# A change to a kernel

A Trainium2 kernel in Tile for eight cores. Each change is traced through the code before it is run; then its result is given, and at the end why.

## The inputs

From the reference program:

~~~python
kernel_name = 'mk_xattn_ffn_d1_seqx_r4_7411a9'
~~~

The reference program's inputs, by name, type and shape, before any split over the cores:

~~~text
x: bfloat16 [2, 512, 256]
ctx_1024: bfloat16 [2, 1024, 256]
L0_xattn_cos: bfloat16 [1024, 32]
L0_xattn_sin: bfloat16 [1024, 32]
L0_xattn_ln_lat_g: bfloat16 [256]
L0_xattn_ln_lat_b: bfloat16 [256]
L0_xattn_ln_ctx_g: bfloat16 [256]
L0_xattn_ln_ctx_b: bfloat16 [256]
L0_xattn_Wq: bfloat16 [256, 1024]
L0_xattn_Wkv: bfloat16 [256, 2048]
L0_xattn_Wo: bfloat16 [1024, 256]
L0_xattn_bo: bfloat16 [256]
L0_ffn_wg: bfloat16 [256, 8]
L0_ffn_W: bfloat16 [8, 256, 256]
L0_ffn_b: bfloat16 [8, 256]
~~~

## The kernel

This version passes the check below.

~~~python
import numpy as np
import concourse.bass as bass
from concourse import mybir
from concourse.masks import make_identity
BF = mybir.dt.bfloat16
F32 = mybir.dt.float32
U32 = mybir.dt.uint32
AF = mybir.ActivationFunctionType
OP = mybir.AluOpType
ET = mybir.EngineType
HD = 64
D = 256
EPS = 1e-5
SHIFT = -60.0
E_HI = float(np.exp(np.float64(11.0 + SHIFT)))
E_LO = float(np.exp(np.float64(-11.0 + SHIFT)))
SCALE = 0.125
NE = 8
CAP = 128.0
GROUPS = [list(range(8))]
ALL = ("core_a", "core_b", "hbm")
def input_shard_spec():
    return {
        "x": ("core_a", ("core_b", "hbm"), None),
        "ctx_1024": ("core_a", ("core_b", "hbm"), None),
        "L0_xattn_Wq": (None, ALL),
    }
def kernel(tc, ins, outs):
    nc = tc.nc
    v, s, g, t, sy = nc.vector, nc.scalar, nc.gpsimd, nc.tensor, nc.sync
    out = outs[0]
    Wkv = ins["L0_xattn_Wkv"]
    with tc.sbuf_pool(name="c", bufs=1) as cp, tc.sbuf_pool(name="w", bufs=2) as wp, \
            tc.psum_pool(name="ps", bufs=1) as pp:
        def big(name):
            return pp.tile([128, 1024], F32, name=name, tag="big", bufs=3)
        def bigb(name):
            return pp.tile([128, 2048], BF, name=name, tag="big", bufs=3)
        def one(name, dt=F32):
            return pp.tile([128, 512 if dt == F32 else 1024], dt, name=name, tag="one", bufs=2)
        x_sb = cp.tile([128, D], BF, name="x_sb")
        ctx_sb = cp.tile([128, 2, D], BF, name="ctx_sb")
        wk_sb = cp.tile([128, 2, 128], BF, name="wk_sb")
        wv_sb = cp.tile([128, 2, 128], BF, name="wv_sb")
        wq_sb = cp.tile([128, 2, 128], BF, name="wq_sb")
        cs_sb = cp.tile([128, 2, 4, 2, 32], BF, name="cs_sb")
        gbr = [cp.tile([4, 128], BF, name=f"gbr{i}") for i in range(2)]
        wo_sb = cp.tile([128, 8, D], BF, name="wo_sb")
        we_sb = [cp.tile([128, 4, 2, D], BF, name=f"we_sb{i}") for i in range(2)]
        weT = cp.tile([128, 2, NE * D], BF, name="weT")
        wg_sb = cp.tile([128, 2, NE], BF, name="wg_sb")
        bo_sb = cp.tile([1, D], BF, name="bo_sb")
        be_sb = cp.tile([1, NE * D], BF, name="be_sb")
        for i, nm in enumerate(("L0_xattn_ln_lat_g", "L0_xattn_ln_lat_b", "L0_xattn_ln_ctx_g", "L0_xattn_ln_ctx_b")):
            j = 2 * (i % 2)
            g.dma_start(out=gbr[i // 2][j:j + 2, :], in_=ins[nm][:].rearrange("(k p) -> k p", p=128))
        pid = sy.partition_id()
        s.dma_start(out=x_sb[:], in_=ins["x"][0, :, :])
        s.dma_start(out=ctx_sb[:], in_=ins["ctx_1024"][0, :, :].rearrange("(p t) d -> p t d", t=2))
        s.preload_act_table_set("natural_log_exp_and_others")
        for a, nm in enumerate(("L0_xattn_cos", "L0_xattn_sin")):
            s.dma_start(out=cs_sb[:, a], in_=ins[nm][:, :].rearrange("(g p t) c -> p g t c", g=4, t=2))
        wkv_v = Wkv[:, :].rearrange("(k p) c -> p k c", p=128)
        sy.dma_start(out=wk_sb[:], in_=wkv_v[:, :, bass.ds(pid * 128, 128)])
        sy.dma_start(out=wq_sb[:], in_=ins["L0_xattn_Wq"][:, :].rearrange("(k p) c -> p k c", p=128))
        sy.dma_start(out=wv_sb[:], in_=wkv_v[:, :, bass.ds(pid * 128 + 1024, 128)])
        we_v = ins["L0_ffn_W"][:, :, :].rearrange("e (q p) h -> p e q h", p=128)
        for e in range(4):
            sy.dma_start(out=we_sb[0][:, e], in_=we_v[:, e])
        sy.dma_start(out=wg_sb[:], in_=ins["L0_ffn_wg"][:, :].rearrange("(k p) e -> p k e", p=128))
        sy.dma_start(out=bo_sb[:], in_=ins["L0_xattn_bo"][:].rearrange("(o d) -> o d", o=1))
        sy.dma_start(out=be_sb[:], in_=ins["L0_ffn_b"][:, :].rearrange("(o e) d -> o (e d)", o=1))
        def late_loads():
            sy.dma_start(out=wo_sb[:], in_=ins["L0_xattn_Wo"][:, :].rearrange("(k p) d -> p k d", p=128))
            sy.dma_start(out=we_sb[1][:], in_=we_v[:, 4:8])
        ident = cp.tile([128, 128], BF, name="ident")
        ones_row = cp.tile([1, 128], BF, name="ones_row")
        eps_c = cp.tile([128, 2], F32, name="eps_c")
        va = [cp.tile([128, 8, 2, HD + 1], BF, name=f"va{b}") for b in range(2)]
        zw = cp.tile([128, 512], BF, name="zw")
        wsw = cp.tile([128, 2, 2, HD], BF, name="wsw")
        csx = cp.tile([128, 2, 2, 4, 4, 32], BF, name="csx")
        cT = [cp.tile([128, 2, 512], BF, name=f"cT{i}") for i in range(2)]
        iota_e = cp.tile([128, NE], F32, name="iota_e")
        Lm = cp.tile([128, 128], BF, name="Lm")
        pmt = cp.tile([128, 16, 128], BF, name="pmt")
        pm = cp.tile([128, 8, 128], BF, name="pm")
        st = cp.tile([128, 3, 6], F32, name="st")
        mv = cp.tile([128, 3, 2], F32, name="mv")
        lnv = cp.tile([128, 3], F32, name="lnv")
        rs = cp.tile([128, 3], F32, name="rs")
        xn = cp.tile([128, 1, D], BF, name="xn")
        ctxn = cp.tile([128, 2, D], BF, name="ctxn")
        xTl = cp.tile([128, 2, 2, 64], BF, name="xTl")
        cTl = [cp.tile([128, 2, 128], BF, name=f"cTl{i}") for i in range(2)]
        xall = [cp.tile([128, 8, 2, 64], BF, name=f"xall{i}") for i in range(2)]
        call = [cp.tile([128, 8, 2, 128], BF, name=f"call{i}") for i in range(2)]
        gbf = [cp.tile([128, 4], F32, name=f"gbf{i}") for i in range(2)]
        qT = [cp.tile([128, 2, 256], BF, name=f"qT{n}") for n in range(2)]
        kT = [[cp.tile([128, 512], BF, name=f"kT{b}{i}") for i in range(2)] for b in range(2)]
        on = [[cp.tile([128, 2, 2, HD], BF, name=f"on{b}{n}") for n in range(2)] for b in range(2)]
        ot = cp.tile([128, 8, 2, 64], BF, name="ot")
        rcv = cp.tile([128, 8, 2, 64], BF, name="rcv")
        oh_all = cp.tile([128, 8, NE], BF, name="oh_all")
        ohb = cp.tile([128, NE], BF, name="ohb")
        fin = cp.tile([128, D], BF, name="fin")
        fin_all = [cp.tile([32, 8, D], BF, name=f"fin_all{b}") for b in range(4)]
        def warm(ps, n):
            for _ in range(n):
                t.matmul(ps, zw[:, 0:128], zw[:], start=True, stop=True)
        def rstd(lo, hi, scale, col):
            s.activation(lnv[:, lo:hi], mv[:, lo:hi, 1], AF.Ln, scale=scale, bias=eps_c[:, col:col + 1])
            s.activation(rs[:, lo:hi], lnv[:, lo:hi], AF.Exp, scale=-0.5)
        def norm(dst, src, i):
            v.tensor_scalar(dst, src, mv[:, i, 0:1], rs[:, i:i + 1], op0=OP.subtract, op1=OP.mult)
        def aff(dst, src, gi, k):
            v.tensor_scalar(dst, src, gbf[gi][:, k:k + 1], gbf[gi][:, 2 + k:3 + k], op0=OP.mult, op1=OP.add)
        def load_gb(gi):
            gps = one("gps", BF)
            t.transpose(gps[:, 0:4], gbr[gi][:], ident[0:4, 0:4])
            v.tensor_copy(gbf[gi][:], gps[:, 0:4])
        def cs_build(eng, a, i):
            src = cs_sb[:, a, :, i].unsqueeze(2).to_broadcast([128, 4, 4, 32])
            if eng is s:
                s.copy(csx[:, i, a], src)
            else:
                eng.tensor_copy(csx[:, i, a], src)
        def cs_transp(i):
            cps = bigb("cps")
            for a in range(2):
                for j in range(4):
                    c = a * 512 + j * 128
                    t.transpose(cps[:, c:c + 128], csx[:, i, a, j].rearrange("p r c -> p (r c)"), ident[:])
            return cps
        def transp(tp, c0, src):
            for k in range(2):
                t.transpose(tp[:, c0 + k * 128:c0 + (k + 1) * 128], src[:, k * 128:(k + 1) * 128], ident[:])
        def we_transp(q, tp):
            for k in range(2):
                for e in range(2):
                    for fq in range(2):
                        c = k * 512 + e * 256 + fq * 128
                        ee = 2 * q + e
                        t.transpose(tp[:, c:c + 128], we_sb[ee // 4][:, ee % 4, fq, k * 128:(k + 1) * 128], ident[:])
        def we_evac(eng, q, tp):
            dst, src = weT[:, :, q * 512:(q + 1) * 512], tp[:, 0:1024].rearrange("p (k n) -> p k n", k=2)
            if eng is s:
                s.copy(dst, src)
            else:
                v.tensor_copy(dst, src)
        def kpair(name):
            kk = big(name)
            return [kk[:, 0:512], kk[:, 512:1024]]
        def mm_k(b, i, kk, g0=0, g1=4):
            n = (g1 - g0) * 128
            for w in range(2):
                for k in range(2):
                    lhs = wk_sb[:, k] if w == 0 else wsw[:, k].rearrange("p h c -> p (h c)")
                    t.matmul(kk[w][:, 0:n], lhs, call[i][:, b * 4 + g0:b * 4 + g1, k], start=k == 0, stop=k == 1)
        def ev_k(b, i, kk, eng, g0=0, g1=4):
            n = (g1 - g0) * 128
            sl = slice(g0 * 128, g1 * 128)
            t1 = wp.tile([128, 2, 512], BF, name="kt1", bufs=2)
            for w in range(2):
                v.tensor_tensor(t1[:, w, 0:n], kk[w][:, 0:n], cT[i][:, w, sl], op=OP.mult)
            eng.tensor_tensor(kT[b][i][:, sl], t1[:, 0, 0:n], t1[:, 1, 0:n], op=OP.add)
        def mm_q(n, qq):
            for b in range(2):
                for k in range(2):
                    t.matmul(qq[:, b * 256:(b + 1) * 256], wq_sb[:, k], xall[n][:, b * 4:(b + 1) * 4, k], start=k == 0, stop=k == 1)
        def ev_q(eng, n, qq):
            dst = qT[n][:].rearrange("p b n -> p (b n)")
            if eng is s:
                s.copy(dst, qq[:, 0:512])
            else:
                v.tensor_copy(dst, qq[:, 0:512])
        def mm_v(b, i, vv):
            for gg in range(4):
                for k in range(2):
                    t.matmul(vv[:, gg * 128:(gg + 1) * 128], call[i][:, b * 4 + gg, k], wv_sb[:, k], start=k == 0, stop=k == 1)
        def ev_v(eng, b, i, vv):
            dst = va[b][:, i * 4:(i + 1) * 4, :, 0:HD]
            src = vv[:, 0:512].rearrange("p (g h c) -> p g h c", g=4, h=2)
            if eng is s:
                s.copy(dst, src)
            else:
                v.tensor_copy(dst, src)
        P = {}
        O = {}
        cnt = {}
        def qk(b, n, i, gp):
            ps = big("sps")
            for u in range(2):
                gg = gp * 2 + u
                for h in range(2):
                    c = h * 512 + u * 256
                    t.matmul(ps[:, c:c + 256], kT[b][i][h * 64:(h + 1) * 64, gg * 128:(gg + 1) * 128],
                             qT[n][h * 64:(h + 1) * 64, b], start=True, stop=True)
            p_sb = wp.tile([128, 2, 2, 256], BF, name="p_sb", bufs=10)
            s.activation(p_sb[:].rearrange("p h i n -> p (h i n)"), ps[:], AF.Exp, scale=SCALE, bias=SHIFT)
            P[b, n, i, gp] = p_sb
        def cl(key):
            v.tensor_scalar(P[key][:], P[key][:], E_HI, E_LO, op0=OP.min, op1=OP.max)
        def av(b, n, i, gp):
            if (b, n) not in O:
                O[b, n] = pp.tile([128, 4, HD + 1], F32, name="ops", tag="one", bufs=2)
                cnt[b, n] = 0
            for h in range(2):
                for u in range(2):
                    for jj in range(2):
                        cnt[b, n] += 1
                        t.matmul(O[b, n][:, jj * 2 + h], P[b, n, i, gp][:, h, u, jj * 128:(jj + 1) * 128], va[b][:, i * 4 + gp * 2 + u, h],
                                 start=cnt[b, n] == 1, stop=cnt[b, n] == 32, skip_group_check=True)
        def fin_o(b, n):
            rz = wp.tile([128, 4, 1], F32, name="rz", bufs=2)
            v.reciprocal(rz[:], O[b, n][:, :, HD:HD + 1])
            v.tensor_tensor(on[b][n][:].rearrange("p j h d -> p (j h) d"), O[b, n][:, :, 0:HD], rz[:].to_broadcast([128, 4, HD]), op=OP.mult)
        def otr(b, n, tp):
            for jj in range(2):
                t.transpose(tp[:, b * 1024 + jj * 128:b * 1024 + (jj + 1) * 128], on[b][n][:, jj].rearrange("p h d -> p (h d)"), ident[:])
            v.tensor_copy(ot[:, b * 4:(b + 1) * 4, n], tp[:, b * 1024:b * 1024 + 256].rearrange("p (s f) -> p s f", f=64))
        with tc.manual_schedule(engines={ET.PE, ET.Activation, ET.DVE, ET.Pool}):
            make_identity(nc, ident[:])
            v.memset(zw[:], 0.0)
            v.memset(ones_row[:], 1.0)
            v.memset(eps_c[:, 0:1], EPS)
            v.memset(eps_c[:, 1:2], EPS * EPS)
            for b in range(2):
                v.memset(va[b][:, :, :, HD:HD + 1], 1.0)
            shared = [xall[0][:], xall[1][:], call[0][:], call[1][:], rcv[:], oh_all[:], fin_all[0][:], fin_all[1][:], fin_all[2][:], fin_all[3][:]]
            with tc.collective(replica_groups=GROUPS, shared_outs=shared, sems=10) as cc:
                def bcast(i, dst, src):
                    cc.remote_dma_broadcast_einops(dst[:], src, remote_sem=cc.sems[i], repeat="R p k n -> S p R k n")
                    cc.wait_inc(cc.sems[i], 16, acquire=[dst[:]])
                def a2a():
                    cc.remote_dma_broadcast_einops(rcv[:], ot[:], remote_sem=cc.sems[3], rearrange="R p S n f -> S p R n f")
                    cc.wait_inc(cc.sems[3], 16, acquire=[rcv[:]])
                wu = big("wu")
                warm(wu[:, 0:512], 8)
                cs_build(g, 0, 1)
                cs_build(g, 1, 1)
                v.bn_stats(st[:, 0], x_sb[:])
                v.bn_aggr(mv[:, 0], st[:, 0])
                rstd(0, 1, 1.0 + EPS, 1)
                v.bn_stats(st[:, 1], ctx_sb[:, 0])
                v.bn_stats(st[:, 2], ctx_sb[:, 1])
                norm(xn[:, 0], x_sb[:], 0)
                v.bn_aggr(mv[:, 1], st[:, 1])
                v.bn_aggr(mv[:, 2], st[:, 2])
                rstd(1, 3, 1.0, 0)
                cs_build(s, 0, 0)
                cs_build(s, 1, 0)
                load_gb(0)
                tpx = one("tpx", BF)
                transp(tpx, 0, xn[:, 0])
                for k in range(2):
                    aff(xTl[:, :, k], tpx[:, k * 128:(k + 1) * 128].rearrange("p (u n) -> p u n", u=2), 0, k)
                bcast(0, xall[0], xTl[:, 0])
                norm(ctxn[:, 0], ctx_sb[:, 0], 1)
                load_gb(1)
                norm(ctxn[:, 1], ctx_sb[:, 1], 2)
                warm(wu[:, 0:512], 1)
                for i in range(2):
                    tpc = one("tpc", BF)
                    transp(tpc, 0, ctxn[:, i])
                    for k in range(2):
                        aff(cTl[i][:, k], tpc[:, k * 128:(k + 1) * 128], 1, k)
                    bcast(1 + i, call[i], cTl[i][:])
                bcast(8, xall[1], xTl[:, 1])
                g.tensor_copy(wsw[:, :, :, 32:64], wk_sb[:].rearrange("p k (h c) -> p k h c", h=2)[:, :, :, 0:32])
                g.tensor_scalar(wsw[:, :, :, 0:32], wk_sb[:].rearrange("p k (h c) -> p k h c", h=2)[:, :, :, 32:64], -1.0, None, op0=OP.mult)
                for i in range(2):
                    cps = cs_transp(i)
                    s.copy(cT[i][:], cps[:, 0:1024].rearrange("p (a n) -> p a n", a=2))
                for q in range(2):
                    tp = one("wtp", BF)
                    we_transp(q, tp)
                    we_evac(v, q, tp)
                g.iota(iota_e[:], pattern=[[1, NE]], base=0, channel_multiplier=0, allow_small_or_imprecise_dtypes=True)
                g.memset(Lm[:], 1.0)
                g.affine_select(out=Lm[:], in_=Lm[:], compare_op=OP.is_ge, fill=0.0, base=-1,
                                pattern=[[1, 128]], channel_multiplier=-1)
                g.memset(pmt[:, 0:8], 1.0)
                g.memset(pmt[:, 8:16], 0.0)
                order = [(0, 0, 0, 0), (0, 0, 0, 1), (1, 0, 0, 0), (1, 0, 0, 1), (0, 0, 1, 0), (0, 0, 1, 1), (1, 0, 1, 0), (1, 0, 1, 1)]
                order += [(b, 1, i, gp) for b in range(2) for i in range(2) for gp in range(2)]
                L = len(order)
                qq = big("qq0")
                mm_q(0, qq)
                ev_q(s, 0, qq)
                ka = kpair("ka")
                mm_k(0, 0, ka, 0, 2)
                kb = kpair("kb")
                mm_k(0, 0, kb, 2, 4)
                kc = [one("kc0"), one("kc1")]
                mm_k(1, 0, kc)
                kcs = cp.tile([128, 2, 512], BF, name="kcs")
                for w in range(2):
                    s.copy(kcs[:, w], kc[w][:, 0:512])
                ev_k(0, 0, ka, v, 0, 2)
                qk(*order[0])
                ev_k(0, 0, kb, v, 2, 4)
                qk(*order[1])
                kd = kpair("kd")
                mm_k(0, 1, kd)
                v.tensor_tensor(kcs[:], kcs[:], cT[0][:], op=OP.mult)
                v.tensor_tensor(kT[1][0][:], kcs[:, 0], kcs[:, 1], op=OP.add)
                ke = [one("ke0"), one("ke1")]
                mm_k(1, 1, ke)
                ev_k(0, 1, kd, v)
                v.memset(wo_sb[0:1, 0, 0:1], 0.0)
                v.memset(we_sb[1][0:1, 0, 0, 0:1], 0.0)
                late_loads()
                ev_k(1, 1, ke, v)
                def f_v(b, i, eng, pool=big):
                    vv = pool("vv")
                    mm_v(b, i, vv)
                    ev_v(eng, b, i, vv)
                def f_q():
                    qq = big("qq1")
                    mm_q(1, qq)
                    ev_q(s, 1, qq)
                def f_we(q):
                    tp = one("wtp", BF)
                    we_transp(q, tp)
                    we_evac(s, q, tp)
                ys = []
                def f_y0():
                    ys.append(big(f"y{len(ys)}"))
                    for c in range(2):
                        e = (len(ys) - 1) * 2 + c
                        t.matmul(ys[-1][:, c * 512:(c + 1) * 512], ones_row[:], be_sb[:, e * 512:(e + 1) * 512], start=True, stop=False)
                otp = {}
                def f_otr(b, n):
                    otp[b, n] = bigb("otp")
                    otr(b, n, otp[b, n])
                mid = {0: [lambda: f_v(0, 0, s)], 1: [lambda: f_v(1, 0, s)], 2: [f_q],
                       3: [lambda: f_v(0, 1, v)], 4: [lambda: f_v(1, 1, v)],
                       10: [lambda: f_otr(0, 0)], 12: [lambda: f_otr(1, 0)], 14: [f_y0]}
                post = {8: [lambda: fin_o(0, 0)], 9: [lambda: fin_o(1, 0)], 14: [lambda: fin_o(0, 1)]}
                avq = []
                for m in range(L):
                    if m + 2 < L:
                        qk(*order[m + 2])
                    for f in mid.get(m, []):
                        f()
                    cl(order[m])
                    for f in post.get(m, []):
                        f()
                    if m == 9:
                        g.tensor_copy(pm[:], pmt[:, bass.ds(8 - g.partition_id(), 8), :])
                    avq.append(order[m])
                    lag = 3 if m < 6 else (2 if m < L - 1 else 1)
                    while len(avq) >= lag:
                        av(*avq.pop(0))
                fin_o(1, 1)
                f_otr(0, 1)
                f_otr(1, 1)
                a2a()
                x1 = one("x1")
                t.matmul(x1[:, 0:D], ident[:], x_sb[:], start=True, stop=False)
                f_we(2)
                f_y0()
                f_we(3)
                for r in range(8):
                    for n in range(2):
                        t.matmul(x1[n * 64:(n + 1) * 64, 0:D], rcv[:, r, n], wo_sb[:, r], start=False, stop=False, skip_group_check=True)
                t.matmul(x1[:, 0:D], ones_row[:], bo_sb[:], start=False, stop=True)
                wu = big("wu2")
                warm(wu[:, 512:1024], 5)
                st2 = cp.tile([128, 6], F32, name="st2")
                mv2 = cp.tile([128, 2], F32, name="mv2")
                ln2 = cp.tile([128, 1], F32, name="ln2")
                rs2 = cp.tile([128, 1], F32, name="rs2")
                h_sb = cp.tile([128, D], BF, name="h_sb")
                x1s = cp.tile([128, D], F32, name="x1s")
                hT = cp.tile([128, 2, 128], BF, name="hT")
                v.bn_stats(st2[:], x1[:, 0:D])
                v.bn_aggr(mv2[:], st2[:])
                s.activation(ln2[:], mv2[:, 1:2], AF.Ln, bias=eps_c[:, 0:1])
                s.activation(rs2[:], ln2[:], AF.Exp, scale=-0.5)
                v.tensor_scalar(h_sb[:], x1[:, 0:D], mv2[:, 0:1], rs2[:], op0=OP.subtract, op1=OP.mult)
                s.copy(x1s[:], x1[:, 0:D])
                tp = one("htp", BF)
                for k in range(2):
                    t.transpose(tp[:, k * 128:(k + 1) * 128], h_sb[:, k * 128:(k + 1) * 128], ident[:])
                v.tensor_copy(hT[:].rearrange("p k n -> p (k n)"), tp[:, 0:256])
                lg = wu
                for k in range(2):
                    t.matmul(lg[:, 0:NE], hT[:, k], wg_sb[:, k], start=k == 0, stop=k == 1)
                ysb = cp.tile([128, NE * D], BF, name="ysb")
                for c in range(4):
                    for k in range(2):
                        t.matmul(ys[c // 2][:, (c % 2) * 512:(c % 2 + 1) * 512], hT[:, k], weT[:, k, c * 512:(c + 1) * 512], start=False, stop=k == 1)
                m8 = cp.tile([128, 8], F32, name="m8")
                i8 = cp.tile([128, 8], U32, name="i8")
                nm = cp.tile([128, 1], F32, name="nm")
                esum = cp.tile([128, 1], F32, name="esum")
                ej = cp.tile([128, NE], F32, name="ej")
                gate = cp.tile([128, 1], F32, name="gate")
                ohf = cp.tile([128, NE], F32, name="ohf")
                ohg = cp.tile([128, NE], F32, name="ohg")
                dg = cp.tile([128, NE, 128], BF, name="dg")
                v.max(m8[:], lg[:, 0:NE])
                v.max_index(i8[:], m8[:], lg[:, 0:NE])
                v.tensor_scalar(ohb[:], iota_e[:], i8[:, 0:1], None, op0=OP.is_equal)
                cc.remote_dma_broadcast_einops(oh_all[:], ohb[:], remote_sem=cc.sems[5], repeat="R p e -> S p R e")
                cc.wait_inc(cc.sems[5], 16, acquire=[oh_all[:]])
                def ysb_evac(eng, c):
                    sl = slice(c * 512, (c + 1) * 512)
                    src = ys[c // 2][:, (c % 2) * 512:(c % 2 + 1) * 512]
                    if eng is s:
                        s.copy(ysb[:, sl], src)
                    else:
                        v.tensor_copy(ysb[:, sl], src)
                yo = one("yo")
                loc = one("loc")
                def sel(e):
                    t.matmul(yo[:, 0:D], dg[:, e], ysb[:, e * D:(e + 1) * D], start=e == 0, stop=e == NE - 1)
                v.tensor_scalar(ohf[:], iota_e[:], i8[:, 0:1], None, op0=OP.is_equal)
                v.tensor_scalar(nm[:], m8[:, 0:1], -1.0, None, op0=OP.mult)
                ysb_evac(s, 0)
                s.activation(ej[:], lg[:, 0:NE], AF.Exp, bias=nm[:], accum_out=esum[:])
                for e in range(NE):
                    v.tensor_scalar(dg[:, e], ident[:], ohf[:, e:e + 1], None, op0=OP.mult)
                ysb_evac(s, 1)
                ysb_evac(s, 2)
                v.reciprocal(gate[:], esum[:])
                v.tensor_scalar(ohg[:], ohf[:], gate[:], None, op0=OP.mult)
                ysb_evac(v, 3)
                t.matmul(loc[:, 0:NE], Lm[:], ohb[:], start=True, stop=False)
                for e in range(4):
                    sel(e)
                for c in range(8):
                    t.matmul(loc[:, 0:NE], pm[:, c], oh_all[:, c], start=False, stop=c == 7)
                for e in range(4, 8):
                    sel(e)
                kj = cp.tile([128, NE], F32, name="kj")
                kg = cp.tile([128, 1], F32, name="kg")
                v.scalar_tensor_tensor(kj[:], loc[:, 0:NE], CAP, ohg[:], op0=OP.is_lt, op1=OP.mult, accum_out=kg[:])
                v.scalar_tensor_tensor(fin[:], yo[:, 0:D], kg[:], x1s[:], op0=OP.mult, op1=OP.add)
                fsem = [4, 6, 7, 9]
                for b in range(4):
                    cc.remote_dma_broadcast_einops(fin_all[b][:], fin[b * 32:(b + 1) * 32, :], remote_sem=cc.sems[fsem[b]], repeat="R p f -> S p R f")
                for b in range(4):
                    cc.wait_inc(cc.sems[fsem[b]], 16, acquire=[fin_all[b][:]])
        out_v = out[:, :, :].rearrange("b (j u i) f -> u i (b j) f", u=4, i=32)
        for b in range(4):
            eng = sy if b % 2 == 0 else s
            eng.dma_start(out=out_v[b], in_=fin_all[b][:])
~~~

## The check

Each version is built for the chip and then run in the instruction-level simulator with its race detector on. The run must end, and the outputs must be finite and agree with the reference within bounds. A version can fail by a data race, a semaphore race, a deadlock, NaN or inf, wrong values, a read of memory that it has not written, or a refusal by the build. The simulator fills memory that was never written with NaN and refuses most reads of bytes that still belong to an earlier tile. Tile gives a tile its slot at its first write; tiles of one tag take their slots in the order in which the code first writes them, while other ready work may be reordered; a deadlock over slots is found when the kernel is built.

## Change 1, to the kernel above

~~~diff
--- before.py
+++ after.py
@@ -51,15 +51,15 @@
         wg_sb = cp.tile([128, 2, NE], BF, name="wg_sb")
         bo_sb = cp.tile([1, D], BF, name="bo_sb")
         be_sb = cp.tile([1, NE * D], BF, name="be_sb")
-        for i, nm in enumerate(("L0_xattn_ln_lat_g", "L0_xattn_ln_lat_b", "L0_xattn_ln_ctx_g", "L0_xattn_ln_ctx_b")):
+        for i, nm in ((2, "L0_xattn_ln_ctx_g"), (3, "L0_xattn_ln_ctx_b"), (0, "L0_xattn_ln_lat_g"), (1, "L0_xattn_ln_lat_b")):
             j = 2 * (i % 2)
             g.dma_start(out=gbr[i // 2][j:j + 2, :], in_=ins[nm][:].rearrange("(k p) -> k p", p=128))
         pid = sy.partition_id()
+        s.dma_start(out=ctx_sb[:], in_=ins["ctx_1024"][0, :, :].rearrange("(p t) d -> p t d", t=2))
         s.dma_start(out=x_sb[:], in_=ins["x"][0, :, :])
-        s.dma_start(out=ctx_sb[:], in_=ins["ctx_1024"][0, :, :].rearrange("(p t) d -> p t d", t=2))
-        s.preload_act_table_set("natural_log_exp_and_others")
         for a, nm in enumerate(("L0_xattn_cos", "L0_xattn_sin")):
             s.dma_start(out=cs_sb[:, a], in_=ins[nm][:, :].rearrange("(g p t) c -> p g t c", g=4, t=2))
+        s.preload_act_table_set("natural_log_exp_and_others")
         wkv_v = Wkv[:, :].rearrange("(k p) c -> p k c", p=128)
         sy.dma_start(out=wk_sb[:], in_=wkv_v[:, :, bass.ds(pid * 128, 128)])
         sy.dma_start(out=wq_sb[:], in_=ins["L0_xattn_Wq"][:, :].rearrange("(k p) c -> p k c", p=128))
@@ -237,45 +237,50 @@
                     cc.wait_inc(cc.sems[3], 16, acquire=[rcv[:]])
                 wu = big("wu")
                 warm(wu[:, 0:512], 8)
-                cs_build(g, 0, 1)
-                cs_build(g, 1, 1)
-                v.bn_stats(st[:, 0], x_sb[:])
-                v.bn_aggr(mv[:, 0], st[:, 0])
-                rstd(0, 1, 1.0 + EPS, 1)
-                v.bn_stats(st[:, 1], ctx_sb[:, 0])
-                v.bn_stats(st[:, 2], ctx_sb[:, 1])
-                norm(xn[:, 0], x_sb[:], 0)
-                v.bn_aggr(mv[:, 1], st[:, 1])
-                v.bn_aggr(mv[:, 2], st[:, 2])
-                rstd(1, 3, 1.0, 0)
-                cs_build(s, 0, 0)
-                cs_build(s, 1, 0)
-                load_gb(0)
-                tpx = one("tpx", BF)
-                transp(tpx, 0, xn[:, 0])
-                for k in range(2):
-                    aff(xTl[:, :, k], tpx[:, k * 128:(k + 1) * 128].rearrange("p (u n) -> p u n", u=2), 0, k)
-                bcast(0, xall[0], xTl[:, 0])
-                norm(ctxn[:, 0], ctx_sb[:, 0], 1)
-                load_gb(1)
-                norm(ctxn[:, 1], ctx_sb[:, 1], 2)
-                warm(wu[:, 0:512], 1)
-                for i in range(2):
+                cs_build(g, 0, 0)
+                cs_build(g, 1, 0)
+                def ln_gather(i):
                     tpc = one("tpc", BF)
                     transp(tpc, 0, ctxn[:, i])
                     for k in range(2):
                         aff(cTl[i][:, k], tpc[:, k * 128:(k + 1) * 128], 1, k)
-                    bcast(1 + i, call[i], cTl[i][:])
+                v.bn_stats(st[:, 1], ctx_sb[:, 0])
+                v.bn_aggr(mv[:, 1], st[:, 1])
+                rstd(1, 2, 1.0, 0)
+                v.bn_stats(st[:, 2], ctx_sb[:, 1])
+                v.bn_stats(st[:, 0], x_sb[:])
+                norm(ctxn[:, 0], ctx_sb[:, 0], 1)
+                v.bn_aggr(mv[:, 0], st[:, 0])
+                v.bn_aggr(mv[:, 2], st[:, 2])
+                rstd(0, 1, 1.0 + EPS, 1)
+                rstd(2, 3, 1.0, 0)
+                load_gb(1)
+                ln_gather(0)
+                bcast(1, call[0], cTl[0][:])
+                cs_build(s, 0, 1)
+                cs_build(s, 1, 1)
+                warm(wu[:, 0:512], 1)
+                load_gb(0)
+                norm(xn[:, 0], x_sb[:], 0)
+                tpx = one("tpx", BF)
+                transp(tpx, 0, xn[:, 0])
+                norm(ctxn[:, 1], ctx_sb[:, 1], 2)
+                for k in range(2):
+                    aff(xTl[:, :, k], tpx[:, k * 128:(k + 1) * 128].rearrange("p (u n) -> p u n", u=2), 0, k)
+                bcast(0, xall[0], xTl[:, 0])
                 bcast(8, xall[1], xTl[:, 1])
+                cps0 = cs_transp(0)
+                s.copy(cT[0][:], cps0[:, 0:1024].rearrange("p (a n) -> p a n", a=2))
+                ln_gather(1)
+                bcast(2, call[1], cTl[1][:])
                 g.tensor_copy(wsw[:, :, :, 32:64], wk_sb[:].rearrange("p k (h c) -> p k h c", h=2)[:, :, :, 0:32])
                 g.tensor_scalar(wsw[:, :, :, 0:32], wk_sb[:].rearrange("p k (h c) -> p k h c", h=2)[:, :, :, 32:64], -1.0, None, op0=OP.mult)
-                for i in range(2):
-                    cps = cs_transp(i)
-                    s.copy(cT[i][:], cps[:, 0:1024].rearrange("p (a n) -> p a n", a=2))
-                for q in range(2):
-                    tp = one("wtp", BF)
-                    we_transp(q, tp)
-                    we_evac(v, q, tp)
+                warm(wu[:, 0:512], 3)
+                cps1 = cs_transp(1)
+                s.copy(cT[1][:], cps1[:, 0:1024].rearrange("p (a n) -> p a n", a=2))
+                tp = one("wtp", BF)
+                we_transp(0, tp)
+                we_evac(v, 0, tp)
                 g.iota(iota_e[:], pattern=[[1, NE]], base=0, channel_multiplier=0, allow_small_or_imprecise_dtypes=True)
                 g.memset(Lm[:], 1.0)
                 g.affine_select(out=Lm[:], in_=Lm[:], compare_op=OP.is_ge, fill=0.0, base=-1,
@@ -324,6 +329,10 @@
                     tp = one("wtp", BF)
                     we_transp(q, tp)
                     we_evac(s, q, tp)
+                def f_we1():
+                    tp = bigb("wtp1")
+                    we_transp(1, tp)
+                    we_evac(v, 1, tp)
                 ys = []
                 def f_y0():
                     ys.append(big(f"y{len(ys)}"))
@@ -336,7 +345,7 @@
                     otr(b, n, otp[b, n])
                 mid = {0: [lambda: f_v(0, 0, s)], 1: [lambda: f_v(1, 0, s)], 2: [f_q],
                        3: [lambda: f_v(0, 1, v)], 4: [lambda: f_v(1, 1, v)],
-                       10: [lambda: f_otr(0, 0)], 12: [lambda: f_otr(1, 0)], 14: [f_y0]}
+                       10: [lambda: f_otr(0, 0)], 11: [f_we1], 12: [lambda: f_otr(1, 0)], 14: [f_y0]}
                 post = {8: [lambda: fin_o(0, 0)], 9: [lambda: fin_o(1, 0)], 14: [lambda: fin_o(0, 1)]}
                 avq = []
                 for m in range(L):
~~~

### Trace

1. The diff, hunk by hunk.
 - Loads: the `gbr` DMAs on the Pool queue are reordered as (2, 3, 0, 1); `ctx_sb` is loaded before `x_sb` on the Activation queue; `preload_act_table_set` moves behind the cos and sin loads.
 - Prologue: `cs_build` on g now takes i=0 and on s takes i=1. The context LayerNorm goes first, `rstd` is split into (1,2), (0,1), (2,3), `load_gb(1)` precedes `load_gb(0)`, and the broadcasts come in the order 1, 0, 8, 2. `cps0` and `cps1` (tag "big") replace the loop; `warm(wu, 3)` is added; only `we_transp(0)` stays.
 - `f_we1` is new: a `bigb("wtp1")` tile, tag "big".
 - `mid` gains `11: [f_we1]`.

2. The `gbr` loop. `i // 2` gives 1, 1, 0, 0 and `j = 2 * (i % 2)` gives 0, 2, 0, 2. So `gbr[1]` rows 0:2 hold ctx_g, rows 2:4 ctx_b, and `gbr[0]` holds lat_g and lat_b. These are the old contents under the same indices. `load_gb(1)` transposes `gbr[1]` into `gbf[1]`, which `aff(..., 1, k)` reads; `load_gb(0)` feeds `aff(..., 0, k)`. Both calls precede their affs on PE and DVE.

3. Statistics. Column 1 of `st`, `mv`: `bn_stats(st[:,1])`, `bn_aggr(mv[:,1])`, `rstd(1,2,1.0,0)`, then `norm(ctxn[:,0],…,1)`. Column 0: `bn_stats(st[:,0], x_sb)`, `bn_aggr`, `rstd(0,1,1.0+EPS,1)`, read later by `norm(xn…,0)`. Column 2: `bn_stats(st[:,2])`, `bn_aggr`, `rstd(2,3,1.0,0)`, read by `norm(ctxn[:,1],…,2)`. Each `rs` column is written in code before its reader, and scale and eps column match the old ones: lat uses 1+EPS with EPS², ctx uses 1.0 with EPS. `lnv` and `rs` are bufs=1 tiles in one pool and never reallocated.

4. Engine order in the prologue, since `manual_schedule` keeps each queue in code order. DVE: `norm(ctxn0)` waits for Activation's `rstd(1,2)`, which waits for `bn_aggr(mv1)`, ahead of it on DVE. `rstd(0,1)` and `rstd(2,3)` wait for aggregates that stand behind `norm(ctxn0)`; no cycle follows, since `norm(ctxn0)` needs only the earlier `rstd`. PE: `load_gb(1)` transposes, DVE copies, `transp(tpc0)` needs `norm(ctxn0)`. Then `load_gb(0)`, then `transp(tpx)` after `norm(xn)`. On DVE, `norm(ctxn1)` stands between `norm(xn)` and the `aff`s of `tpx`, and needs only `rs` column 2. Everything points backward.

5. Tag "one", two slots. First writes: gps(1), tpc0, gps(0), tpx, tpc1, wtp, then kc0, kc1, ke0, ke1, then ops. gps(0) takes gps(1)'s slot after its copy; tpx takes tpc0's after the two affs; tpc1 takes gps(0)'s after its copy; wtp takes tpx's after its affs; kc0 takes tpc1's and kc1 takes wtp's, whose evacuation on DVE comes earlier in code. Each release precedes the new first write in code. Previously two wtp tiles stood there; now one does, which changes only parity.

6. Tag "big", three slots of 4 KiB, two banks each. `wu` is first written by `warm(…,8)`, then again by `warm(…,1)` and `warm(…,3)`. Could `cps0` or `cps1` need `wu`'s slot while `wu` is still to be written? cps0 takes slot 2, cps1 slot 3; `warm(wu,3)` comes before cps1, and `qq0` is the fourth tile, taking `wu`'s slot after the last warm or cps0's after its copy. `ka` then takes the other of those two, and `kb` waits for cps1's copy; both copies stand earlier on Activation.

7. The same tag in the loop. At m=11 `qk(order[13])` comes first, then `f_we1`. Sequence near there: m=10: sps(12), otp(0,0); m=11: sps(13), wtp1; m=12: sps(14), otp(1,0); m=13: sps(15); m=14: y0. Three slots, FIFO by release: sps(12) is released by its exp on Activation; otp(0,0) by DVE's copy; wtp1 by DVE's `we_evac`, which follows its own transposes. sps(13) needs an sps(11)-era slot, free after an exp. At m=12 sps(14) needs the oldest, sps(12), freed by an exp already issued; otp(1,0) needs otp(0,0) or sps(13), whose readers stand earlier. Does any reader wait on a later write? `we_evac(v)` at m=11 stands before `cl(order[11])` on DVE; PE's transposes at m=11 wait on a slot whose reader is at m=10 or before. No cycle.

8. Later "big" tiles: y0, otp(0,1), otp(1,1), then a second y, wu2. `y0` stays live to the end, leaving two slots: otp(0,1) and otp(1,1) take them, y1 takes otp(0,1)'s after its DVE copy, wu2 takes otp(1,1)'s. wtp1 is finished before `y0`, so this tail is unchanged. In `f_we(2)` and `f_we(3)` tag "one" holds x1 and wtp, after ops(0,1) and ops(1,1) are freed by `fin_o`.

9. `wtp1` bytes. `bigb` is [128, 2048] BF, 4 KiB; `we_transp` writes columns 0..1023 as c = k*512+e*256+fq*128, at most 1023, all in the first bank. `we_evac` reads `tp[:, 0:1024]` and writes `weT[:, :, 512:1024]`. For q=1, ee is 2 and 3, in `we_sb[0]`, loaded by the early sync DMAs; `late_loads` touches only `we_sb[1]`. Readers of `weT` come at the y matmuls, after `we_evac`. A bf16 transpose writing a bf16 PSUM tile is the same form as in `wtp`, which the Trainium skill allows: transposes write the input dtype uncast, and aligned pairs land in place.

10. `csx` and `cT`. g builds `csx[:,0,a]`, SBUF to SBUF, legal on Pool; s builds `csx[:,1,a]`. `cs_transp(0)` reads index 0 for `cT[0]`, `cs_transp(1)` index 1 for `cT[1]`. All four slices are written before their reads. Activation's `cs_build(s,·,1)` stands after the rstds and before the cT copies.

11. Broadcasts. Semaphore indices: call[0] on 1, xall[0] on 0, xall[1] on 8, call[1] on 2; the others 3, 5, 4, 6, 7, 9. Each of the ten is used once, with one `wait_inc` of 16 and one acquired buffer, so different increments cannot meet one wait. Could reordering make cores wait on one another? Every core runs the same order, and the first send reads only local data. Sources `cTl[0]`, `xTl[:,0]`, `xTl[:,1]`, `cTl[1]` are each written once and never rewritten. Both halves of `xTl` are written by the `aff` pair before either send.

12. Pool queue: `cs_build(g)` precedes any send if Pool issues them, then `wsw` after the last; it waits for `wk_sb` only. The `wsw` reader is `mm_k`, later. If the waits sit on Pool, they depend on remote sends whose local causes stand before them: `ln_gather(1)` needs `norm(ctxn1)`, free of any remote data.

13. The table preload after the DMAs stands before every activation, so only timing alters.

14. Weighing. No certain fault appeared. The riskiest new access is `wtp1` in the three "big" slots at m=11, closed by `we_evac(v, 1, tp)` standing directly behind its transposes and ahead of `cl(order[11])`. The forecast is a pass.

Verdict before the run: it passes the check (chance of passing: 88 in 100).

### Result

The version passed the check.

## Why change 1 passed

A near version read memory that it had not written, or went out of bounds:

~~~text
concourse.bass_interp.WorkerFailure: Worker process crashed during simulation: 1 (exit code 1), 2 (exit code 1), 3 (exit code 1), 5 (exit code 1), 6 (exit code 1), 7 (exit code 1), 8 (exit code 1)
Worker 1 raised RuntimeError: Attempt to read data for sbuf tensor weT_114 (id: 17) accessed memory that's uninitialized
(The other workers' errors are in this exception's `raised`, and on stderr.)
~~~

From that version to this one:

~~~diff
--- before.py
+++ after.py
@@ -330,4 +330,8 @@
                     we_transp(q, tp)
                     we_evac(s, q, tp)
+                def f_we1():
+                    tp = bigb("wtp1")
+                    we_transp(1, tp)
+                    we_evac(v, 1, tp)
                 ys = []
                 def f_y0():
@@ -342,5 +346,5 @@
                 mid = {0: [lambda: f_v(0, 0, s)], 1: [lambda: f_v(1, 0, s)], 2: [f_q],
                        3: [lambda: f_v(0, 1, v)], 4: [lambda: f_v(1, 1, v)],
-                       10: [lambda: f_otr(0, 0)], 12: [lambda: f_otr(1, 0)], 14: [f_y0]}
+                       10: [lambda: f_otr(0, 0)], 11: [f_we1], 12: [lambda: f_otr(1, 0)], 14: [f_y0]}
                 post = {8: [lambda: fin_o(0, 0)], 9: [lambda: fin_o(1, 0)], 14: [lambda: fin_o(0, 1)]}
                 avq = []
~~~

The easiest thing to break is the coverage of `weT`, [128, 2, 2048], which is filled in quarters of 512 columns. The old prologue loop wrote q=0 and q=1. Hunk 2 leaves only `we_transp(0, tp)` and `we_evac(v, 0, tp)`, and `f_we(2)` and `f_we(3)` write columns 1024 to 2047 later. Columns 512 to 1023 then have one writer left, `f_we1`, through `we_evac(v, 1, tp)`, and it runs only because `mid` has `11: [f_we1]`.

The reader is the y matmul over `weT[:, k, c * 512:(c + 1) * 512]`, whose c=1 trip needs that quarter. The near version lacks both `f_we1` and its `mid` entry, and its message names `weT_114` as uninitialized; in the code only the c=1 matmul reads that quarter. The deciding rule, that a read of unwritten memory fails, comes from the check and the message.

The added tile also closes: `f_we1` fills and evacuates `wtp1` within trip m=11. It can take the "big" slot that `sps(12)` leaves after its exp, or another that an earlier tile leaves. The later `sps(15)` can take it after the DVE copy, so no wait points forward. The simulator pass does not settle how the chip behaves.

The trace in hindsight. Step 9 decided it: it gave `weT[:, :, 512:1024]` to `we_evac` with q=1, ahead of the y matmuls. It did not name the four quarters as a total.

False: step 9, "`late_loads` touches only `we_sb[1]`"; it also loads `wo_sb`. Step 4, `norm(ctxn1)` "needs only `rs` column 2"; it also reads `mv` column 2 and `ctx_sb`. The same step says that `norm(ctxn0)` "needs only the earlier `rstd`"; it also reads `mv` column 1 and `ctx_sb`. Step 7, "sps(14) needs the oldest, sps(12)", says more than the code shows: the order of first write fixes which tile takes a slot next, not whose slot it is. No cycle arises either way.

Step 12 rested on "If the waits sit on Pool"; by default `wait_inc` executes nothing and holds no engine. The pass settles the slot and semaphore doubts for the check.

To carry over. When a loop that fills parts of a buffer is cut down and one part moves into a scheduled helper, list every part the reader needs, and check that each still has a writer that is actually called before that read.
